# A change to a kernel

A Trainium2 kernel in raw Bass. Each change is traced through the code before it is run; then its result is given, and at the end why.

## The inputs

From the reference program:

~~~python
kernel_name = 'mk_conv_attn_hybrid_d2_conv_nhwc1024_r4_ac42e3'
~~~

The reference program's inputs, by name, type and shape:

~~~text
x: float32 [16, 16, 16, 256]
L0_conv_t: float32 [16]
L0_conv_weights1: float32 [16, 16, 16, 2]
L0_conv_ke_weights: float32 [4, 8, 32]
L0_conv_ke_bias: float32 [1, 1, 32]
L1_attn_W_q: float32 [256, 256]
L1_attn_W_k: float32 [256, 256]
L1_attn_W_v: float32 [256, 256]
L1_attn_W_o: float32 [256, 256]
L1_ffn_router_w: float32 [256, 8]
L1_ffn_w_fc: float32 [8, 256, 1024]
L1_ffn_w_proj: float32 [8, 1024, 256]
~~~

## The kernel

This version passes the check below. Parts that the changes do not touch are left out, as marked.

~~~python
from contextlib import ExitStack
import numpy as np
import concourse.bass as bass
from concourse import mybir
F32 = mybir.dt.float32
BF16 = mybir.dt.bfloat16
F32R = mybir.dt.float32r
I32 = mybir.dt.int32
ALU = mybir.AluOpType
ACT = mybir.ActivationFunctionType
AX_X = mybir.AxisListType.X
P = 128
B, HT, WI, D = 16, 16, 16, 256
TOK = B * HT * WI
SEQ = HT * WI
NT = TOK // P
DH = D // P
MODES = 16
MC = 2 * MODES
NG = WI * MC // P
HEADS, MIDCH = 4, 32
CHUNKS = 4
CB = B // CHUNKS
CT = CB * DH
GN_EPS, LN_EPS = 1e-5, 1e-5
E, DFF = 8, 1024
# ... lines 27 to 30 left out
PT = NT // PAIRS
WHERE = 64
# ... lines 33 to 44 left out
PI_LOW = 3.1415925
def two_pi_parts():
    parts, rest = [], TWO_PI
    for _ in range(3):
        step = 2.0 ** (np.floor(np.log2(rest)) - 8)
        parts.append(float(np.floor(rest / step) * step))
# ... lines 51 to 57 stand in the diff
    return [a[:, int(end - n):int(end)] for end, n in zip(ends, parts)]
def constants():
    l = np.arange(D)
    x = np.arange(MODES)
    angle = 2 * np.pi * np.outer(l, x) / D
    dft = np.stack([np.cos(angle), -np.sin(angle)], axis=-1).reshape(D, MC)
    weight = np.where(x == 0, 1.0, 2.0)[:, None] / D
    idft = np.stack([np.cos(angle.T) * weight, -np.sin(angle.T) * weight], axis=1).reshape(MC, D)
    same_mode = np.repeat(np.repeat(np.eye(MODES), 2, 0), 2, 1)
    c, c2 = np.arange(MC)[:, None] % 2, np.arange(MC)[None, :] % 2
    sign_r = np.where((c == 1) & (c2 == 0), -1.0, 1.0)
    sign_i = np.where((c == 0) & (c2 == 1), 1.0, -1.0)
    masks = np.stack([same_mode * sign_r, same_mode * sign_i, same_mode * (c == 0)], axis=1)
    masks = np.tile(masks, (4, 1, 1))
    q, k = np.arange(P)[:, None], np.arange(P)[None, :]
    causal = np.where(k <= q, 0.0, MASKED)
    half = MIDCH // 2
    steps = -np.float32(np.log(10000.0)) * np.arange(half, dtype=np.float32) / np.float32(half)
    freqs = np.exp(steps.astype(np.float64)).astype(np.float32)
    angles = np.stack([np.tile(freqs, 2), np.repeat([1.0, 0.0], half), np.repeat([0.0, 1.0], half)], axis=1)
    f = np.float32
    fill = np.zeros((P, 2, ROW), np.float32)
    fill.view(np.int32)[:, :, ROW_ID] = TOK + np.arange(2)[None, :] * P + np.arange(P)[:, None]
    ids = (np.arange(NT)[None, :] * P + np.arange(P)[:, None]).astype(np.int32)
    experts = np.stack([np.tile(E - np.arange(E), (P, PT, 1)), np.tile(REGION * np.arange(E), (P, PT, 1))], axis=1)
# ... lines 83 to 89 stand in the diff
def hybrid_block(nc, x_tok_d, x_ch_d, time_in_d, conv_in_d, w_in_d, attn_in_d, w_ffn_d, c_ident_d, c_idft_d, c_fill_d,
                 c_ids_d, c_numbers_d, out_d, slots_d):
    with ExitStack() as ctx:
        start = -(-nc.sbuf_base // 32) * 32
        ctx.enter_context(nc.sbuf_tensor("arena", [P, nc.sbuf_usable_end - start - 64], mybir.dt.uint8))
        filled = {}
# ... lines 96 to 113 left out
        def at(name, shape, dt=F32):
            return place("attention", name, shape, dt)
        def cv(name, shape, dt=F32):
            return place("conv", name, shape, dt)
# ... lines 118 to 121 left out
        def sem(name):
            return ctx.enter_context(nc.semaphore(name))
# ... lines 124 to 129 left out
        add_id = place("always", "add_id", [P, 2], I32)
        xc = cv("xc", [P, DH, TOK])
        time_in = cv("time_in", [MIDCH, sum(TIME_PARTS)])
        temb_rw, temb_iw, angles, t_row = split(time_in[:, :], TIME_PARTS)
        conv_in = cv("conv_in", [P, sum(CONV_PARTS)])
        mixr_w, mixi_w, masks, dft, group, bias = split(conv_in[:, :], CONV_PARTS)
# ... lines 136 to 141 stand in the diff
        mix_r = cv("mix_r", [P, NG, WI, MODES, 2])
        mix_i = cv("mix_i", [P, NG, WI, MODES, 2])
        mix_abs = cv("mix_abs", [P, WI, MODES, 2])
        sq = cv("sq", [P, NG * WI, 2])
        wsq = cv("wsq", [P, NG * WI])
        wabs = cv("wabs", [P, NG * WI])
        wabs_sum = cv("wabs_sum", [P, WI])
        ang = cv("ang", [MIDCH, 4, HT])
        emb = cv("emb", [MIDCH, HT])
        temb = cv("temb", [P, 2, HT])
        tsq = cv("tsq", [P, 2, HT])
        tpow = cv("tpow", [P, HT])
# ... lines 154 to 170 stand in the diff
        experts = experts.rearrange("p (n t e) -> p n t e", n=2, t=PT)
        router = router.rearrange("p (h e) -> p h e", h=DH)
        causal_16 = at("causal_16", [P, P], BF16)
        ident_16 = at("ident_16", [P, P], BF16)
        spec_parts = at("spec_parts", [3 * MC, SEQ], F32R)
        idft_parts = at("idft_parts", [3 * MC, D], F32R)
# ... lines 177 to 179 left out
        spec = at("spec", [MC, TOK])
        qk_w = at("qk_w", [P, DH, D])
        vo_w = at("vo_w", [P, DH, D])
# ... lines 183 to 187 left out
        xn_t = at("xn_t", [P, DH, SEQ])
        xn2_t = at("xn2_t", [P, DH, SEQ])
        g_t = at("g_t", [P, DH, SEQ])
# ... lines 191 to 207 left out
        before = at("before", [P, PT, E])
# ... lines 209 to 213 left out
        counts = at("counts", [P, 4, E])
# ... lines 215 to 228 left out
        psT1, psT2, psG, psV, psS, psP, psO, psI = banks = [ps(n) for n in (
            "psT1", "psT2", "psG", "psV", "psS", "psP", "psO", "psI")]
        ld_emb, ld_qkvo, ld_conv, ld_attn, ld_ident, ld_idft = (
            sem(n) for n in ("ld_emb", "ld_qkvo", "ld_conv", "ld_attn", "ld_ident", "ld_idft"))
        ld_x = [sem("ld_x_first"), sem("ld_x_rest")]
        ld_xc = [sem(f"ld_xc{c}") for c in range(CHUNKS)]
        emb_step, emb_ready, sin_ready, temb_mm, temb_step, temb_ready = (
            sem(n) for n in ("emb_step", "emb_ready", "sin_ready", "temb_mm", "temb_step", "temb_ready"))
# ... lines 237 to 244 stand in the diff
            sem(n) for n in ("spec_upper", "spec_upper_act", "idft_mm", "x1_ready", "xn_ready"))
        stats_ready, mv_ready, var_ready, rs_ready, shift_ready = (
            [sem(f"{n}{norm}") for norm in (1, 2)] for n in ("stats_ready", "mv_ready", "var_ready", "rs_ready", "shift_ready"))
        t1_mm, xnt_ready, g_mm, gt_ready, v_mm, v_ready, s_mm = (
            sem(n) for n in ("t1_mm", "xnt_ready", "g_mm", "gt_ready", "v_mm", "v_ready", "s_mm"))
        mask_ready, nmax_ready, probs_ready, pt_mm, pt_ready, pv_mm, rinv_ready = (
            sem(n) for n in ("mask_ready", "nmax_ready", "probs_ready", "pt_mm", "pt_ready", "pv_mm", "rinv_ready"))
        x2_ready, xn2_ready, t2_mm, xn2t_ready, r_mm, logits_ready = (
            sem(n) for n in ("x2_ready", "xn2_ready", "t2_mm", "xn2t_ready", "r_mm", "logits_ready"))
        power_ready = sem("power_ready")
        ld_route, ld_numbers, ids_ready, pick_step, ones_ready = (
            sem(n) for n in ("ld_route", "ld_numbers", "ids_ready", "pick_step", "ones_ready"))
        pool_passed, dve_passed, sp_passed, act_passed = (
            sem(n) for n in ("pool_passed", "dve_passed", "sp_passed", "act_passed"))
        top_step, gap_ready, ratio_ready, weights_ready, before_ready = (
            sem(n) for n in ("top_step", "gap_ready", "ratio_ready", "weights_ready", "before_ready"))
        where_mm, where_read, slot_step, slot_ready, x2_stored = (
            sem(n) for n in ("where_mm", "where_read", "slot_step", "slot_ready", "x2_stored"))
        scattered_early, scattered_ending = sem("scattered_early"), sem("scattered_ending")
        spec_lower = sem("spec_lower")
        wabs_summed, exp_loaded = sem("wabs_summed"), sem("exp_loaded")
        need_step, slots_complete, late_ready = sem("need_step"), sem("slots_complete"), sem("late_ready")
        rows_ready = sem("rows_ready")
        counts_mm, plan_step, plan_ready, filled_up, idle_stored = (
            sem(n) for n in ("counts_mm", "plan_step", "plan_ready", "filled_up", "idle_stored"))
        ld_w = sem("ld_w")
        xg_loaded, xg_t_mm, x_hi_ready, x_lo_ready, meta_read, up_mm, gelu_done, h_hi_ready, h_ready = (
            sem(n) for n in ("xg_loaded", "xg_t_mm", "x_hi_ready", "x_lo_ready", "meta_read", "up_mm", "gelu_done", "h_hi_ready", "h_ready"))
        fc_hi_ready, fc_lo_ready, pj_hi_ready, pj_lo_ready, down_mm, y_ready, id_ready, y_added = (
            sem(n) for n in ("fc_hi_ready", "fc_lo_ready", "pj_hi_ready", "pj_lo_ready", "down_mm", "y_ready", "id_ready", "y_added"))
# ... lines 275 to 280 stand in the diff
            return not isinstance(b, int) or b > 0
        def weights_in(eng, e):
            if e:
                eng.wait_ge(ld_w, 16 * e)
            eng.dma_start(w_ffn[:, (e + LATE) % E, :], w_ffn_d[e]).then_inc(ld_w, 16)
        def slots_there(eng):
# ... lines 287 to 320 left out
        def _(sp):
            sp.dma_start(time_in[:, :], time_in_d).then_inc(ld_emb, 16)
            sp.dma_start(conv_in[:, :], conv_in_d).then_inc(ld_conv, 16)
            for c in range(CHUNKS):
                n = TOK // CHUNKS
                sp.dma_start(xc[:, :, c * n:(c + 1) * n],
                             x_ch_d.rearrange("(h p) n -> p h n", p=P)[:, :, c * n:(c + 1) * n]).then_inc(ld_xc[c], 16)
            sp.dma_start(w_in[:, :, :, :], w_in_d).then_inc(ld_qkvo, 16)
            sp.dma_start(attn_in[:, :], attn_in_d).then_inc(ld_attn, 16)
            sp.dma_start(ident[:, :], c_ident_d).then_inc(ld_ident, 16)
            sp.dma_start(idft[:, :], c_idft_d).then_inc(ld_idft, 16)
            for n, at in enumerate((slice(0, NT // 4), slice(NT // 4, NT))):
                sp.dma_start(x[:, at, :], x_tok_d.rearrange("(n p) d -> p n d", p=P)[:, at, :]).then_inc(ld_x[n], 16)
            for dst, src in ((ids[:, :], c_ids_d), (fill[:, :, :], c_fill_d)):
                sp.dma_start(dst, src).then_inc(ld_route, 16)
            sp.dma_start(numbers[:, :, :], c_numbers_d).then_inc(ld_numbers, 16)
            sp.wait_ge(ld_route, 16 * 2)
            sp.dma_start(slots_d[IDLE_ROW:IDLE_ROW + GS].rearrange("(s p) r -> p s r", p=P), fill[:, :, :]).then_inc(idle_stored, 16)
            sp.dma_start(out_d[TOK:TOK + GS].rearrange("(s p) d -> p s d", p=P), fill[:, :, 0:D]).then_inc(x2_stored, 16)
            sp.wait_ge(mix_mm, NG)
            sp.wait_ge(qkvo_mm, 2)
            sp.wait_ge(exp_loaded, 1)
            sp.wait_ge(spec_ready, WI)
            for e in range(E - LATE):
                weights_in(sp, e)
            with sp.Fori(0, B) as b:
                sp.wait_ge(x2_ready, b * 2 + 2)
                sp.dma_start(out_d[bass.ds(b * SEQ, SEQ)].rearrange("(s p) d -> p s d", p=P),
                             x[:, bass.ds(b * 2, 2), :]).then_inc(x2_stored, 16)
            sp.wait_ge(plan_ready, 2)
            for e in range(E):
                at_row = sp.value_load(tail[0:1, e:e + 1], min_val=e * REGION, max_val=e * REGION + TOK)
                sp.dma_start(slots_d[bass.ds(at_row, GS)].rearrange("(s p) r -> p s r", p=P),
                             fill[:, :, :]).then_inc(filled_up, 16)
            after_attention(sp)
            slots_there(sp)
            sp.wait_ge(idle_stored, 16)
            sp.wait_ge(meta_read, 2)
            sp.wait_ge(xg_t_mm, 1)
            load_group(sp, 1)
            sp.wait_ge(late_ready, 1)
            for n in range(LATE):
                if n < LATE - 1:
                    behind = sp.value_load(late_need[0:1, n:n + 1], min_val=16, max_val=16 * LATE_BEHIND[n])
                    sp.wait_ge(xg_loaded, behind)
                    sp.sem_inc(sp_passed, 1)
                else:
                    sp.wait_ge(xg_loaded, 16 * LATE_BEHIND[n])
                weights_in(sp, E - LATE + n)
            sp.wait_ge(y_added, 32 * GROUPS)
        @block.gpsimd
        def _(pool):
# ... lines 373 to 390 stand in the diff
            pool.wait_ge(mix_built, 2 * NG + 1)
            nc.gpsimd.tensor_copy(idft_parts[2 * MC:, :], idft[:, :]).then_inc(idft_ready, 1)
            pool.wait_ge(idft_ready, 1)
            nc.gpsimd.tensor_tensor(idft_parts[MC:2 * MC, :], idft[:, :], idft_parts[0:MC, :].bitcast(F32),
                                    ALU.subtract).then_inc(idft_ready, 1)
            pool.wait_ge(idft_ready, 2)
            def gate():
                pool.sem_inc(pool_passed, 1)
            def rsqrt(b, norm):
                t = NORM_TILES[norm]
                pool.wait_ge(var_ready[norm], b + 1)
                nc.gpsimd.tensor_tensor(rs[:, t], rs[:, t], power[:, t], ALU.pow).then_inc(rs_ready[norm], 1)
            def split_spec(b):
                this = spec[:, bass.ds(b * SEQ, SEQ)]
                pool.wait_ge(idft_mm, b)
                gate()
                nc.gpsimd.tensor_copy(spec_parts[0:MC, :], this).then_inc(spec_upper, 1)
                pool.wait_ge(spec_upper, b + 1)
                gate()
                nc.gpsimd.tensor_tensor(spec_parts[2 * MC:, :], this, spec_parts[0:MC, :].bitcast(F32),
                                        ALU.subtract).then_inc(spec_lower, 1)
                pool.wait_ge(spec_lower, b + 1)
                gate()
            def scatter(b, s, n):
# ... lines 415 to 419 left out
                nc.gpsimd.indirect_dma_start(
                    slots_d, bass.IndirectOffsetOnAxis(ap=slot[:, j, n, t % PT:t % PT + 1], axis=0), rows[:, t, :],
# ... lines 422 to 440 left out
            def add(g):
# ... lines 442 to 449 left out
                for s in range(2):
                    nc.gpsimd.indirect_dma_start(
                        out_d, bass.IndirectOffsetOnAxis(ap=add_id[:, s:s + 1], axis=0), y[:, s, :], None,
                        compute_op=ALU.add).then_inc(y_added, 16)
            def proj_lower(g):
                e = pool.value_load(table[0:1, 0, bass.ds(g, 1)], min_val=0, max_val=E - 1)
                for a in range(2):
                    pool.wait_ge(pj_hi_ready, g * 2 + a + 1)
                    nc.gpsimd.tensor_tensor(
                        pj_lo[:, 4 * a:4 * a + 4, :],
                        w_ffn[:, bass.ds(e, 1), (2 + a) * DFF:(3 + a) * DFF].rearrange("p a (c d) -> p (a c) d", d=D),
                        pj_hi[:, 4 * a:4 * a + 4, :].bitcast(F32), ALU.subtract).then_inc(pj_lo_ready, 1)
# ... lines 462 to 466 left out
            add(0)
            with pool.Fori(2, GROUPS) as g:
                proj_lower(g)
                add(g - 1)
            add(GROUPS - 1)
        @block.scalar
# ... lines 473 to 495 stand in the diff
                act.wait_ge(t1_mm, b + 1)
                if later(b):
                    act.wait_ge(s_mm, b)
                copy(xn_t[:, :, :], psT1[:, :], xnt_ready)
            def keys_in(b):
# ... lines 501 to 507 left out
            def probs_out(b):
# ... lines 509 to 511 left out
                copy(p_t[:, :], psP[:, 0:3 * P], pt_ready)
# ... lines 513 to 522 left out
            def softmax(b):
# ... lines 524 to 527 left out
                nc.scalar.activation(p_b[:, 0:P], psS[:, 0:P], ACT.Exp, bias=nmax[:, 0:1],
                                     accum_out=rsum[:, 0:1]).then_inc(probs_ready, 1)
                nc.scalar.activation(p_b[:, P:3 * P], psS[:, P:3 * P], ACT.Exp, bias=nmax[:, 1:2],
                                     accum_out=rsum[:, 1:2]).then_inc(probs_ready, 1)
            def upper_spec(b):
                act.wait_ge(idft_mm, b)
                copy(spec_parts[MC:2 * MC, :], spec[:, bass.ds(b * SEQ, SEQ)], spec_upper_act)
# ... lines 535 to 586 left out
            def x_upper(g):
# ... lines 588 to 590 left out
                copy(x_hi[:, :, :], psS[:, :], x_hi_ready)
# ... lines 592 to 594 left out
            def outputs(g):
# ... lines 596 to 598 left out
                for s, bank in enumerate((psP, psO)):
                    nc.scalar.activation(y[:, s, :], bank[:, 0:D], ACT.Copy,
# ... lines 601 to 634 left out
        def _(dve):
# ... lines 636 to 646 left out
            link(v.tensor_scalar(a, t_row[:, :], angles[:, 0:1], None, ALU.mult))
            link(v.tensor_scalar(turns, a, 1 / TWO_PI, MAGIC, ALU.mult, ALU.add))
            link(v.tensor_scalar(turns, turns, MAGIC, None, ALU.subtract))
            for turn in two_pi_parts():
                link(v.scalar_tensor_tensor(a, turns, -turn, a, ALU.mult, ALU.add))
            link(v.tensor_scalar(a, a, PI_LOW, -PI_LOW, ALU.min, ALU.max))
# ... lines 653 to 663 stand in the diff
                    v.tensor_scalar(temb[:, c, :], psT1[:, c * HT:(c + 1) * HT], bias[:, c:c + 1], None,
                                    ALU.add).then_inc(temb_step, 1)
                dve.wait_ge(temb_step, 2)
# ... lines 667 to 720 stand in the diff
            for g in range(NG):
                dve.wait_ge(dft_mm, g + 1)
                for z, c in ((zr, 0), (zi, 1)):
                    v.tensor_tensor(z[:, g, :, :], banks[g][:, 0:B * HT],
                                    temb[:, c:c + 1, :].broadcast_to([P, B, HT]), ALU.mult).then_inc(z_ready, 1)
            dve.wait_ge(inv_ready, 1)
            for o in range(WI):
                og, j = o // 4, o % 4
                if j == 0:
                    dve.wait_ge(mix_mm, og + 1)
                quarter = slice(32 * j, 32 * j + 32)
                v.tensor_tensor(spec[:, :].rearrange("p (b t o) -> p b t o", b=B, o=WI)[:, :, :, o],
                                banks[4 + og][quarter, 0:B * HT],
                                inv[quarter, og * HT:(og + 1) * HT].unsqueeze(1).broadcast_to([32, B, HT]),
                                ALU.mult).then_inc(spec_ready, 1)
            def tiles_of(b):
                return x[:, bass.ds(b * 2, 2), :]
            def conv_out(b):
                dve.wait_ge(idft_mm, b + 1)
                v.tensor_tensor(tiles_of(b), psI[:, :], tiles_of(b), ALU.add).then_inc(x1_ready, 1)
            def sums_inverse(b):
                dve.wait_ge(probs_ready, b * 2 + 2)
                v.reciprocal(rinv[:, :], rsum[:, :]).then_inc(rinv_ready, 1)
            def attn_out(b):
# ... lines 745 to 747 left out
                for s in range(2):
                    v.scalar_tensor_tensor(x_in[:, s, :], psO[:, s * D:(s + 1) * D], rinv[:, s:s + 1], x_in[:, s, :],
                                           ALU.mult, ALU.add).then_inc(x2_ready, 1)
            def variances(b, norm):
# ... lines 752 to 755 left out
                for n in range(t.start, t.stop):
                    ins = v.bn_aggr(mv[:, n, :], st[:, n, :])
                ins.then_inc(mv_ready[norm], 1)
                dve.wait_ge(mv_ready[norm], b + 1)
                v.tensor_scalar(rs[:, t], mv[:, t, 1], LN_EPS, None, ALU.add).then_inc(var_ready[norm], 1)
            def shifts(b, norm):
                t = NORM_TILES[norm]
                dve.wait_ge(rs_ready[norm], b + 1)
                v.scalar_tensor_tensor(shift[:, t], mv[:, t, 0], -1.0, rs[:, t], ALU.mult, ALU.mult).then_inc(shift_ready[norm], 1)
            def highest(b):
# ... lines 766 to 768 left out
                v.tensor_reduce(nmax[:, 0:1], psS[:, 0:P], AX_X, ALU.max, negate=True)
                v.tensor_reduce(nmax[:, 1:2], psS[:, P:3 * P], AX_X, ALU.max, negate=True).then_inc(nmax_ready, 1)
            def wide(a):
                return a.unsqueeze(2).broadcast_to([P, PT, E])
            def logits_in(b, half, where_too):
# ... lines 774 to 776 left out
                v.tensor_copy(logits[:, 2 * half:2 * half + 2, :], psT2[:, 0:2 * E]).then_inc(logits_ready, 1)
            def pick(j, choices):
# ... lines 779 to 786 left out
                for n in choices:
                    then(v.tensor_reduce(best[:, n, :], left, AX_X, ALU.max))
# ... lines 789 to 799 left out
                v.tensor_tensor(gap[:, :], best[:, 1, :], best[:, 0, :], ALU.subtract).then_inc(gap_ready, 1)
                assert count[0] == STEPS
            def count_picks(j):
                if later(j):
                    dve.wait_ge(where_mm, j)
                    v.tensor_tensor(before[:, 0], before[:, PT - 1], picked[:, PT - 1], ALU.add).then_inc(before_ready, 1)
# ... lines 806 to 808 left out
                v.tensor_tensor(picked[:, :, :], hot[:, 0], hot[:, 1], ALU.add).then_inc(before_ready, 1)
                for t in range(1, PT):
                    dve.wait_ge(before_ready, j * (PT + 1) + t + 1)
                    v.tensor_tensor(before[:, t], before[:, t - 1], picked[:, t - 1], ALU.add).then_inc(before_ready, 1)
            def weigh(j):
# ... lines 814 to 823 left out
                v.tensor_tensor(part[:, 0], hot[:, 0], wide(pick_w[:, 0, :]), ALU.mult).then_inc(pick_step, 1)
# ... lines 825 to 827 left out
                v.tensor_tensor(rows[:, j * PT:(j + 1) * PT, ROW_W:ROW_W + E], part[:, 0], part[:, 1], ALU.add).then_inc(weights_ready, 1)
                dve.wait_ge(weights_ready, j + 1)
            def find_slots(j):
                dve.wait_ge(where_mm, j + 1)
                v.tensor_tensor(where[:, :, :], counts_bank(j)[:, WHERE:WHERE + PT * E], experts[:, 1], ALU.add).then_inc(where_read, 1)
                dve.wait_ge(where_read, j + 1)
                for n in range(PICKS):
                    v.tensor_tensor(part[:, n], hot[:, n], where[:, :, :], ALU.mult).then_inc(slot_step, 1)
                dve.wait_ge(slot_step, j * 3 + 2)
                v.tensor_reduce(slot_f[:, :, :], part[:, :, :, :], AX_X, ALU.add).then_inc(slot_step, 1)
                dve.wait_ge(slot_step, j * 3 + 3)
                v.tensor_copy(slot[:, j], slot_f[:, :, :]).then_inc(slot_ready, 1)
            def need_of_first():
                v.tensor_scalar(need[:, :], where[:, 0, 0:1], float(GS), -1.0,
                                ALU.is_ge, ALU.mult).then_inc(need_step, 1)
                dve.wait_ge(need_step, 1)
                v.tensor_scalar(need[:, :], need[:, :], 2.0, None, ALU.add).then_inc(need_step, 1)
# ... lines 845 to 889 left out
            dve.wait_ge(spec_ready, WI)
            v.tensor_copy(spec_parts[0:MC, :], spec[:, 0:SEQ]).then_inc(spec_upper, 1)
            v.tensor_copy(spec_parts[MC:2 * MC, :], spec[:, 0:SEQ]).then_inc(spec_upper_act, 1)
            dve.wait_ge(spec_upper, 1)
            v.tensor_tensor(spec_parts[2 * MC:, :], spec[:, 0:SEQ], spec_parts[0:MC, :].bitcast(F32),
                            ALU.subtract).then_inc(spec_lower, 1)
# ... lines 896 to 918 left out
            step(v.tensor_reduce(plan[:, 0, :], past[:, :, :], AX_X, ALU.add))
            step(v.tensor_reduce(plan[:, 1, :], past_end[:, :, :], AX_X, ALU.max))
            step(v.tensor_tensor(plan[:, 1, :], numbers[:, :, 0], plan[:, 1, :], ALU.subtract))
            step(v.tensor_scalar(plan[:, 2, :], plan[:, 0, :], float(E), float(GS), ALU.is_lt, ALU.mult))
            step(v.tensor_tensor(plan[:, 1, :], plan[:, 1, :], plan[:, 2, :], ALU.mult))
            step(v.scalar_tensor_tensor(plan[:, 1, :], plan[:, 0, :], float(REGION), plan[:, 1, :], ALU.mult, ALU.add))
# ... lines 925 to 927 left out
            step(v.tensor_scalar(plan[:, 2, :], plan[:, 3, :], float(E - LATE), float(-E), ALU.is_ge, ALU.mult))
            step(v.scalar_tensor_tensor(plan[:, 2, :], plan[:, 3, :], float(LATE), plan[:, 2, :], ALU.add, ALU.add))
            step(v.tensor_copy(table[:, 0, :], plan[:, 2, :]))
            step(v.tensor_scalar(plan[:, 3, :], plan[:, 3, :], 16.0, 16.0, ALU.mult, ALU.add))
# ... lines 932 to 935 left out
            step(v.tensor_scalar(behind_f[:, :], behind_f[:, :], 16.0, None, ALU.mult))
# ... lines 937 to 939 left out
            def lower(out, whole, upper, done):
                v.tensor_tensor(out, whole, upper.bitcast(F32), ALU.subtract).then_inc(done, 1)
# ... lines 942 to 946 left out
            def x_lower(g):
                dve.wait_ge(x_hi_ready, g + 1)
                lower(x_lo[:, :, :], psS[:, :].rearrange("p (h n) -> p h n", h=DH), x_hi[:, :, :], x_lo_ready)
# ... lines 950 to 980 left out
        def _(pe):
            mm = nc.tensor.matmul
            pe.wait_ge(ld_emb, 16)
            pe.wait_ge(sin_ready, 1)
            mm(psT1[:, 0:HT], temb_rw[:, :], emb[:, :], start=True, stop=True)
            mm(psT1[:, HT:2 * HT], temb_iw[:, :], emb[:, :], start=True, stop=True).then_inc(temb_mm, 1)
# ... lines 987 to 1004 stand in the diff
                                     xc[:, hh, :].rearrange("p (n i) -> p i n", i=WI)[:, 4 * g + j, cols],
# ... lines 1006 to 1030 stand in the diff
                            pe.wait_ge(z_ready, 2 * g + n + 1)
                        ins = mm(banks[4 + og][:, 0:B * HT],
                                 w[:, g, og * 4:(og + 1) * 4].rearrange("p o x c -> p (o x c)"),
                                 z[:, g].rearrange("p b t -> p (b t)"), start=(g == 0 and n == 0),
                                 stop=(g == NG - 1 and n == 1))
                ins.then_inc(mix_mm, 1)
            pe.wait_ge(ld_attn, 16)
            pe.wait_ge(ld_ident, 16)
            pe.wait_ge(idft_ready, 2)
            def idft_of(b):
# ... lines 1041 to 1044 left out
                for s in range(2):
                    ins = mm(psI[:, s * D:(s + 1) * D], spec_parts[:, s * P:(s + 1) * P], idft_parts[:, :], start=True, stop=True)
                ins.then_inc(idft_mm, 1)
            def transposes(b, rows_in, bank, ready, done, bank_read, pairs_read=None):
# ... lines 1049 to 1053 left out
                for hh in range(DH):
                    for s in range(2):
                        ins = nc.tensor.transpose(bank[:, hh * SEQ + s * P:hh * SEQ + (s + 1) * P],
                                                  rows_in[:, s, hh * P:(hh + 1) * P], ident[:, :])
                ins.then_inc(done, 1)
            def query_keys(b):
# ... lines 1060 to 1062 left out
                for a in range(DH):
                    for hh in range(DH):
                        ins = mm(psG[:, a * SEQ:(a + 1) * SEQ], qk_w[:, hh, a * P:(a + 1) * P], xn_t[:, hh, :],
                                 start=(hh == 0), stop=(hh == DH - 1))
                ins.then_inc(g_mm, 1)
            def values(b):
# ... lines 1069 to 1071 left out
                for s in range(2):
                    for hh in range(DH):
                        ins = mm(psV[:, s * D:(s + 1) * D], xn_t[:, hh, s * P:(s + 1) * P], vo_w[:, hh, :],
                                 start=(hh == 0), stop=(hh == DH - 1))
                ins.then_inc(v_mm, 1)
            def route(b):
                pe.wait_ge(xn2t_ready, b + 1)
                for s in range(2):
                    for hh in range(DH):
                        ins = mm(psT2[:, s * E:(s + 1) * E], xn2_t[:, hh, s * P:(s + 1) * P],
                                 router[:, hh, :], start=(hh == 0), stop=(hh == DH - 1))
                ins.then_inc(r_mm, 1)
            def count_before(j):
# ... lines 1085 to 1088 left out
                bank = counts_bank(j)[:, WHERE:WHERE + PT * E]
                mm(bank, counting[:, 0, :], picked[:, :, :], start=True, stop=False)
                mm(bank, counting[:, 1, :], before[:, :, :], start=False, stop=True).then_inc(where_mm, 1)
            def scores(b):
# ... lines 1093 to 1095 left out
                for s in range(2):
                    block = psS[:, s * P:(2 * s + 1) * P]
                    q = [g_t[:, hh, s * P:(s + 1) * P] for hh in range(DH)]
                    keys = [xn_t[:, hh, 0:(s + 1) * P] for hh in range(DH)]
                    mm(block, q[0], keys[0], start=True, stop=False)
                    mm(block[:, s * P:(s + 1) * P], ident_16[:, :], causal_16[:, :], start=False, stop=False)
                    ins = mm(block, q[1], keys[1], start=False, stop=True)
                ins.then_inc(s_mm, 1)
            def probs_t(b):
# ... lines 1105 to 1107 left out
                for n in range(3):
                    ins = nc.tensor.transpose(psP[:, n * P:(n + 1) * P], p_b[:, n * P:(n + 1) * P], ident[:, :])
                ins.then_inc(pt_mm, 1)
            def attend(b):
                pe.wait_ge(pt_ready, b + 1)
                pe.wait_ge(v_ready, b + 1)
                if later(b):
                    pe.wait_ge(x2_ready, b * 2)
                mm(psO[:, 0:D], p_t[:, 0:P], v_b[:, 0, :], start=True, stop=True)
                mm(psO[:, D:2 * D], p_t[:, P:2 * P], v_b[:, 0, :], start=True, stop=False)
                mm(psO[:, D:2 * D], p_t[:, 2 * P:3 * P], v_b[:, 1, :], start=False, stop=True).then_inc(pv_mm, 1)
            def pe_slot(k):
# ... lines 1120 to 1128 stand in the diff
                    probs_t(k - 1)
                if on(k):
                    values(k)
                if on(k - 1):
                    attend(k - 1)
                if on(k - 2):
                    transposes(k - 2, rows[:, 2 * k - 4:2 * k - 2, :], psT2, xn2_ready, t2_mm, logits_ready,
                               min((k - 3) // 2, EARLY_PAIRS) if k >= 5 else None)
                if on(k):
                    scores(k)
                if on(k + 1):
                    transposes(k + 1, xn, psT1, xn_ready, t1_mm, xnt_ready)
                if on(k - 2):
# ... lines 1142 to 1150 stand in the diff
            pe.wait_ge(where_read, PAIRS)
            mm(psS[:, 0:E], counting[:, 1, :], before[:, 0], start=True, stop=True).then_inc(counts_mm, 1)
            def three(w_hi, w_lo, m_hi, m_lo):
                return (w_hi, m_hi), (w_hi, m_lo), (w_lo, m_hi)
            def x_transposes(g):
                pe.wait_ge(xg_loaded, g * 16 + 16)
                if later(g):
                    pe.wait_ge(x_lo_ready, g)
                for hh in range(DH):
                    for s in range(2):
                        ins = nc.tensor.transpose(psS[:, hh * GS + s * P:hh * GS + (s + 1) * P],
                                                  xg[:, s, hh * P:(hh + 1) * P], ident[:, :])
                ins.then_inc(xg_t_mm, 1)
            def up(g, par):
                pe.wait_ge(x_lo_ready, g + 1)
                pe.wait_ge(fc_lo_ready, g * 2 + 2)
                for f in range(FC):
# ... lines 1168 to 1171 left out
                    for w, m in three(fc_hi[par], fc_lo[par], x_hi, x_lo):
                        for hh in range(DH):
                            ins = mm(banks[c][:, (f % 2) * GS:(f % 2 + 1) * GS], w[:, hh, f * P:(f + 1) * P], m[:, hh, :],
# ... lines 1175 to 1178 left out
            def down(g):
                if later(g):
                    pe.wait_ge(y_ready, g * 2)
                for f in range(FC):
# ... lines 1183 to 1186 left out
                    for s, bank in enumerate((psP, psO)):
                        for n, (w, m) in enumerate(three(h_hi, h_lo, pj_hi, pj_lo)):
                            ins = mm(bank[:, 0:D], w[:, f, s * P:(s + 1) * P], m[:, f, :],
# ... lines 1190 to 1199 left out
def laid_out(i):
    f = {n: np.asarray(a) for n, a in i.items()}
    flat = f["x"].reshape(TOK, D)
    w = f["L0_conv_weights1"]
    swapped = w[..., ::-1]
    mixr = np.stack([w, swapped], axis=3)
    mixi = np.stack([swapped, w], axis=3)
    def rows(a):
        return np.ascontiguousarray(a.transpose(0, 2, 3, 1, 4).reshape(NG, P, WI, 2).transpose(1, 0, 2, 3))
    ke = f["L0_conv_ke_weights"]
    temb_w = []
    for c in range(2):
        full = np.zeros((HEADS, MIDCH // HEADS, HEADS, MODES, 2), ke.dtype)
        for hd in range(HEADS):
            full[hd, :, hd] = ke[hd, :, c::2, None]
        temb_w.append(full.reshape(MIDCH, P))
    kb = f["L0_conv_ke_bias"].reshape(MODES, 2)
    bias = np.broadcast_to(kb[None, :, None, :], (4, MODES, 2, 2)).reshape(P, 2)
# ... lines 1218 to 1245 left out
~~~

## The check

Each version is built for the chip and then run in the instruction-level simulator with its race detector on. The run must end, and the outputs must be finite and agree with the reference within bounds. A version can fail by a data race, a semaphore race, a deadlock, NaN or inf, wrong values, a read of memory that it has not written, or a refusal by the build. The simulator fills memory that was never written with NaN and refuses most reads of bytes that still belong to an earlier tile.

## Change 1, to the kernel above

~~~diff
--- before.py
+++ after.py
@@ -51,7 +51,7 @@
         rest -= parts[-1]
     return parts + [float(np.float32(rest))]
 TIME_PARTS = (P, P, 3, HT)
-CONV_PARTS = (NG * WI * 2, NG * WI * 2, 3 * MC, DH * MC, P, 2)
+CONV_PARTS = (NG * WI * 2, NG * WI * 2, 3 * MC, DH * MC, 2 * P, 2)
 ATTN_PARTS = (P, P, 2 * P, 2 * PT * E, DH * E)
 def split(a, parts):
     ends = np.cumsum(parts)
@@ -83,7 +83,7 @@
     counting = np.stack([np.triu(np.ones((P, P)), 1), np.ones((P, P))], axis=1)
     numbers = np.broadcast_to(np.arange(GROUPS)[None, :, None], (P, GROUPS, E))
     return {
-        "dft": dft.astype(f), "masks": masks.astype(f), "group": np.kron(np.eye(P // 8), np.full((8, 8), 1 / 8)).astype(f),
+        "dft": dft.astype(f), "masks": masks.astype(f), "group": np.concatenate([np.kron(np.eye(P // 8), np.full((8, 8), 1 / n)) for n in (16, 8 * SEQ)], axis=1).astype(f),
         "angles": angles.astype(f), "causal": causal.astype(f), "counting": counting.astype(f), "experts": experts.astype(f),
         "ident": np.eye(P, dtype=f), "idft": idft.astype(f), "fill": fill, "ids": ids, "numbers": numbers.astype(f),
     }
@@ -136,6 +136,7 @@
         mixr_w, mixi_w = (a.rearrange("p (g o c) -> p g o c", g=NG, o=WI) for a in (mixr_w, mixi_w))
         masks = masks.rearrange("p (n m) -> p n m", n=3)
         dft = dft.rearrange("p (h m) -> p h m", h=DH)
+        group = group.rearrange("p (n q) -> p n q", n=2)
         idft = cv("idft", [MC, D])
         w_in = cv("w_in", [P, 4, DH, D])
         wq, wk, wv, wo_t = (w_in[:, n] for n in range(4))
@@ -154,17 +155,15 @@
         tabs = cv("tabs", [P, HT])
         inv = cv("inv", [P, NG * HT])
         gst = cv("gst", [P, CHUNKS, CT, 6])
-        gmv = cv("gmv", [P, CHUNKS, CT, 2])
-        ggm = cv("ggm", [P, CHUNKS, CT, 2])
+        gmu = cv("gmu", [P, CHUNKS, CT])
         gsq = cv("gsq", [P, CHUNKS, CT])
         gvar = cv("gvar", [P, CHUNKS, CT])
-        gsd = cv("gsd", [P, CHUNKS, CT])
         grs = cv("grs", [P, CHUNKS, CT])
         gnb = cv("gnb", [P, CHUNKS, CT])
         zr = at("zr", [P, NG, B, HT])
         zi = at("zi", [P, NG, B, HT])
         x = at("x", [P, NT, D])
-        power = at("power", [P, 4])
+        power = at("power", [P, 8])
         attn_in = at("attn_in", [P, sum(ATTN_PARTS)])
         ident_in, causal, counting, experts, router = split(attn_in[:, :], ATTN_PARTS)
         counting = counting.rearrange("p (n q) -> p n q", n=2)
@@ -237,8 +236,8 @@
         mix_built, wabs_step, wabs_ready, norm_mm, inv_step, inv_ready = (
             sem(n) for n in ("mix_built", "wabs_step", "wabs_ready", "norm_mm", "inv_step", "inv_ready"))
         qkvo_mm, qkvo_ready = sem("qkvo_mm"), sem("qkvo_ready")
-        gn_step, gn_stats, gn_mm, gn_var, gn_sd, gn_rs, gn_done, gn_done_dve = (
-            sem(n) for n in ("gn_step", "gn_stats", "gn_mm", "gn_var", "gn_sd", "gn_rs", "gn_done", "gn_done_dve"))
+        gn_raw, gn_stats, gn_mm, gn_sq, gn_var, gn_inv, gn_rs, gn_done, gn_done_dve = (
+            sem(n) for n in ("gn_raw", "gn_stats", "gn_mm", "gn_sq", "gn_var", "gn_inv", "gn_rs", "gn_done", "gn_done_dve"))
         dft_mm, z_ready, mix_mm, spec_ready = (sem(n) for n in ("dft_mm", "z_ready", "mix_mm", "spec_ready"))
         idft_step, idft_ready = sem("idft_step"), sem("idft_ready")
         spec_upper, spec_upper_act, idft_mm, x1_ready, xn_ready = (
@@ -275,6 +274,9 @@
         def gn_tile(c, n):
             at = (c * CB + n // DH) * SEQ
             return xc[:, n % DH, at:at + SEQ]
+        def gn_bank(c):
+            return (psS, psP)[c % 2]
+        GN_BY_DVE = 6
         def on(b):
             return not isinstance(b, int) or 0 <= b < B
         def later(b):
@@ -373,18 +375,31 @@
             nc.gpsimd.memset(power[:, :], -0.5).then_inc(power_ready, 1)
             pool.wait_ge(power_ready, 1)
             pool.sem_inc(slots_complete, 1)
+            pool.wait_ge(emb_ready, 1)
             pool.wait_ge(ld_conv, 16)
-            for src, dst, m in ((mixr_w, mix_r, 0), (mixi_w, mix_i, 1)):
-                for g in range(NG):
-                    nc.gpsimd.tensor_tensor(
-                        dst[:, g], src[:, g].unsqueeze(2).broadcast_to([P, WI, MODES, 2]),
-                        masks[:, m].rearrange("p (a x c) -> p a x c", a=1, c=2).broadcast_to([P, WI, MODES, 2]),
-                        ALU.mult).then_inc(mix_built, 1)
+            def mixing(src, dst, m, g):
+                nc.gpsimd.tensor_tensor(
+                    dst[:, g], src[:, g].unsqueeze(2).broadcast_to([P, WI, MODES, 2]),
+                    masks[:, m].rearrange("p (a x c) -> p a x c", a=1, c=2).broadcast_to([P, WI, MODES, 2]),
+                    ALU.mult).then_inc(mix_built, 1)
+            def inverse_root(c):
+                pool.wait_ge(gn_var, c + 1)
+                nc.gpsimd.tensor_tensor(grs[:, c, :], gvar[:, c, :], power[:, :], ALU.pow).then_inc(gn_inv, 1)
+            for g in range(NG):
+                mixing(mixr_w, mix_r, 0, g)
+            inverse_root(0)
+            for g in range(2):
+                mixing(mixi_w, mix_i, 1, g)
+            inverse_root(1)
+            for g in range(2, NG):
+                mixing(mixi_w, mix_i, 1, g)
+            inverse_root(2)
             pool.wait_ge(wabs_summed, 1)
             nc.gpsimd.tensor_tensor(
                 mix_abs[:, :], wabs_sum[:, :].rearrange("p (o x c) -> p o x c", x=1, c=1).broadcast_to([P, WI, MODES, 2]),
                 masks[:, 2].rearrange("p (a x c) -> p a x c", a=1, c=2).broadcast_to([P, WI, MODES, 2]),
                 ALU.mult).then_inc(mix_built, 1)
+            inverse_root(3)
             pool.wait_ge(ld_idft, 16)
             nc.gpsimd.tensor_copy(idft_parts[0:MC, :], idft[:, :]).then_inc(idft_step, 1)
             pool.wait_ge(idft_step, 1)
@@ -473,23 +488,22 @@
         def _(act):
             act.wait_ge(emb_ready, 1)
             nc.scalar.activation(emb[:, :], ang[:, 0, :], ACT.Sin).then_inc(sin_ready, 1)
-            act.wait_ge(wabs_step, 2)
-            nc.scalar.activation(wabs[:, :], wsq[:, :], ACT.Sqrt).then_inc(wabs_ready, 1)
             act.wait_ge(temb_step, 4)
             nc.scalar.activation(tabs[:, :], tpow[:, :], ACT.Sqrt).then_inc(temb_ready, 1)
             for c in range(CHUNKS):
-                act.wait_ge(gn_var, c + 1)
-                nc.scalar.activation(gsd[:, c, :], gvar[:, c, :], ACT.Sqrt).then_inc(gn_sd, 1)
+                if c == 2:
+                    act.wait_ge(wabs_step, 2)
+                    nc.scalar.activation(wabs[:, :], wsq[:, :], ACT.Sqrt).then_inc(wabs_ready, 1)
                 act.wait_ge(gn_rs, c + 1)
-                for n in range(CT if c < CHUNKS - 1 else CT // 2):
+                for n in range(CT if c < CHUNKS - 1 else CT - GN_BY_DVE):
                     tile = gn_tile(c, n)
                     nc.scalar.activation(tile, tile, ACT.Identity, scale=grs[:, c, n:n + 1],
                                          bias=gnb[:, c, n:n + 1]).then_inc(gn_done, 1)
+            for n, (w, bank) in enumerate(((qk_w, psO), (vo_w, psI))):
+                act.wait_ge(qkvo_mm, n + 1)
+                nc.scalar.activation(w[:, :, :], bank[:, :], ACT.Copy).then_inc(qkvo_ready, 1)
             act.wait_ge(temb_ready, 1)
             nc.scalar.activation(tpow[:, :], tabs[:, :], ACT.Exp, scale=-1.0).then_inc(exp_loaded, 1)
-            for n, (w, bank) in enumerate(((qk_w, psS), (vo_w, psP))):
-                act.wait_ge(qkvo_mm, n + 1)
-                nc.scalar.activation(w[:, :, :], bank[:, :], ACT.Copy).then_inc(qkvo_ready, 1)
             def copy(out, src, done, **kw):
                 nc.scalar.activation(out, src, ACT.Copy, **kw).then_inc(done, 1)
             def normed_in(b):
@@ -653,11 +667,15 @@
             link(v.scalar_tensor_tensor(near, a, -1.0, a, ALU.mult, ALU.min))
             link(v.tensor_scalar(near, near, np.pi / 2, angles[:, 2:3], ALU.add, ALU.mult))
             v.scalar_tensor_tensor(a, a, angles[:, 1:2], near, ALU.mult, ALU.add).then_inc(emb_ready, 1)
-            dve.wait_ge(ld_conv, 16)
-            flat = mixr_w[:, :, :, :].rearrange("p g o c -> p (g o) c")
-            v.tensor_tensor(sq[:, :, :], flat, flat, ALU.mult).then_inc(wabs_step, 1)
-            dve.wait_ge(wabs_step, 1)
-            v.tensor_tensor(wsq[:, :], sq[:, :, 0], sq[:, :, 1], ALU.add).then_inc(wabs_step, 1)
+            def wabs_squares():
+                dve.wait_ge(ld_conv, 16)
+                flat = mixr_w[:, :, :, :].rearrange("p g o c -> p (g o) c")
+                v.tensor_tensor(sq[:, :, :], flat, flat, ALU.mult).then_inc(wabs_step, 1)
+                dve.wait_ge(wabs_step, 1)
+                v.tensor_tensor(wsq[:, :], sq[:, :, 0], sq[:, :, 1], ALU.add).then_inc(wabs_step, 1)
+            def wabs_total():
+                dve.wait_ge(wabs_ready, 1)
+                v.tensor_reduce(wabs_sum[:, :], wabs[:, :].rearrange("p (g o) -> p o g", g=NG), AX_X, ALU.add).then_inc(wabs_summed, 1)
             def time_weights():
                 dve.wait_ge(temb_mm, 1)
                 for c in range(2):
@@ -667,54 +685,57 @@
                 v.tensor_tensor(tsq[:, :, :], temb[:, :, :], temb[:, :, :], ALU.mult).then_inc(temb_step, 1)
                 dve.wait_ge(temb_step, 3)
                 v.tensor_tensor(tpow[:, :], tsq[:, 0, :], tsq[:, 1, :], ALU.add).then_inc(temb_step, 1)
-            gn_steps = [0]
-            def gn_link(ins):
-                gn_steps[0] += 1
-                ins.then_inc(gn_step, 1)
-                dve.wait_ge(gn_step, gn_steps[0])
-            def gn_statistics(c):
+            def gn_statistics(c, tiles):
                 dve.wait_ge(ld_xc[c], 16)
-                for n in range(CT):
+                for n in tiles:
                     ins = v.bn_stats(gst[:, c, n, :], gn_tile(c, n))
-                gn_link(ins)
-            def gn_moments(c):
-                for n in range(CT):
-                    ins = v.bn_aggr(gmv[:, c, n, :], gst[:, c, n, :])
-                gn_link(ins)
-                mean, var = gmv[:, c, :, 0], gmv[:, c, :, 1]
-                gn_link(v.tensor_tensor(gsq[:, c, :], mean, mean, ALU.mult))
-                v.tensor_tensor(var, var, gsq[:, c, :], ALU.add).then_inc(gn_stats, 1)
+                if n == CT - 1:
+                    ins.then_inc(gn_raw, 1)
+            def gn_squares(c):
+                dve.wait_ge(gn_raw, c + 1)
+                means, counts = gst[:, c, :, 1:6:3], gst[:, c, :, 0:6:3]
+                v.tensor_tensor(counts, means, means, ALU.mult).then_inc(gn_stats, 1)
             def gn_variance(c):
                 dve.wait_ge(gn_mm, c + 1)
-                gn_link(v.tensor_copy(ggm[:, c, :, :], psO[:, 0:2 * CT]))
-                gn_link(v.tensor_tensor(gsq[:, c, :], ggm[:, c, :, 0], ggm[:, c, :, 0], ALU.mult))
-                gn_link(v.tensor_tensor(gvar[:, c, :], ggm[:, c, :, 1], gsq[:, c, :], ALU.subtract))
-                v.tensor_scalar(gvar[:, c, :], gvar[:, c, :], GN_EPS, None, ALU.add).then_inc(gn_var, 1)
-            def gn_scale(c):
-                dve.wait_ge(gn_sd, c + 1)
-                gn_link(v.reciprocal(grs[:, c, :], gsd[:, c, :]))
-                v.scalar_tensor_tensor(gnb[:, c, :], ggm[:, c, :, 0], -1.0, grs[:, c, :], ALU.mult, ALU.mult).then_inc(gn_rs, 1)
-            gn_statistics(0)
-            gn_moments(0)
-            dve.wait_ge(wabs_ready, 1)
-            v.tensor_reduce(wabs_sum[:, :], wabs[:, :].rearrange("p (g o) -> p o g", g=NG), AX_X, ALU.add).then_inc(wabs_summed, 1)
+                bank = gn_bank(c)
+                v.tensor_copy(gmu[:, c, :], bank[:, CT:2 * CT]).then_inc(gn_sq, 1)
+                dve.wait_ge(gn_sq, 2 * c + 1)
+                v.tensor_tensor(gsq[:, c, :], bank[:, CT:2 * CT], gmu[:, c, :], ALU.mult).then_inc(gn_sq, 1)
+                dve.wait_ge(gn_sq, 2 * c + 2)
+                v.scalar_tensor_tensor(gvar[:, c, :], bank[:, 0:CT], GN_EPS, gsq[:, c, :], ALU.add,
+                                       ALU.subtract).then_inc(gn_var, 1)
+            def gn_shift(c):
+                dve.wait_ge(gn_inv, c + 1)
+                v.scalar_tensor_tensor(gnb[:, c, :], gmu[:, c, :], -1.0, grs[:, c, :], ALU.mult, ALU.mult).then_inc(gn_rs, 1)
+            gn_statistics(0, range(CT))
+            gn_squares(0)
             time_weights()
+            gn_variance(0)
             for c in range(1, CHUNKS):
-                gn_statistics(c)
-                gn_variance(c - 1)
-                gn_moments(c)
-                gn_scale(c - 1)
+                gn_statistics(c, range(4))
+                if c > 1:
+                    gn_variance(c - 1)
+                else:
+                    gn_shift(0)
+                gn_statistics(c, range(4, CT))
+                gn_squares(c)
+                if c > 1:
+                    gn_shift(c - 1)
+                if c == 1:
+                    wabs_squares()
+                if c == 2:
+                    wabs_total()
             gn_variance(CHUNKS - 1)
+            gn_shift(CHUNKS - 1)
+            dve.wait_ge(gn_rs, CHUNKS)
+            for n in range(CT - GN_BY_DVE, CT):
+                tile = gn_tile(CHUNKS - 1, n)
+                v.tensor_scalar(tile, tile, grs[:, CHUNKS - 1, n:n + 1], gnb[:, CHUNKS - 1, n:n + 1], ALU.mult,
+                                ALU.add).then_inc(gn_done_dve, 1)
             dve.wait_ge(norm_mm, 1)
-            v.tensor_scalar(inv[:, :], psI[:, 0:NG * HT], 1e-12, 1.0, ALU.add, ALU.max).then_inc(inv_step, 1)
+            v.tensor_scalar(inv[:, :], psS[:, 2 * CT:2 * CT + NG * HT], 1e-12, 1.0, ALU.add, ALU.max).then_inc(inv_step, 1)
             dve.wait_ge(inv_step, 1)
             v.reciprocal(inv[:, :], inv[:, :]).then_inc(inv_ready, 1)
-            gn_scale(CHUNKS - 1)
-            dve.wait_ge(gn_rs, CHUNKS)
-            for n in range(CT // 2, CT):
-                tile = gn_tile(CHUNKS - 1, n)
-                v.tensor_scalar(tile, tile, ggm[:, CHUNKS - 1, n, 0:1], grs[:, CHUNKS - 1, n:n + 1], ALU.subtract,
-                                ALU.mult).then_inc(gn_done_dve, 1)
             dve.wait_ge(ld_attn, 16)
             v.tensor_copy(causal_16[:, :], causal).then_inc(mask_ready, 1)
             v.tensor_copy(ident_16[:, :], ident_in).then_inc(mask_ready, 1)
@@ -987,18 +1008,23 @@
             pe.wait_ge(ld_conv, 16)
             def group_means(c):
                 pe.wait_ge(gn_stats, c + 1)
-                if c:
-                    pe.wait_ge(gn_var, c)
-                mm(psO[:, 0:2 * CT], group[:, :], gmv[:, c, :, :], start=True, stop=True).then_inc(gn_mm, 1)
+                if c > 1:
+                    pe.wait_ge(gn_var, c - 1)
+                bank = gn_bank(c)
+                for n in range(2):
+                    mm(bank[:, 0:2 * CT], group[:, 0, :], gst[:, c, :, 3 * n:3 * n + 2].rearrange("p n k -> p k n"),
+                       start=(n == 0), stop=False)
+                mm(bank[:, 0:CT], group[:, 1, :], gst[:, c, :, 2], start=False, stop=False)
+                mm(bank[:, 0:CT], group[:, 1, :], gst[:, c, :, 5], start=False, stop=True).then_inc(gn_mm, 1)
             def fold(w, m, bank):
                 for a in range(DH):
                     for e in range(DH):
                         ins = mm(bank[:, a * D:(a + 1) * D], w[:, e, a * P:(a + 1) * P], m[:, e, :],
                                  start=(e == 0), stop=(e == DH - 1))
                 ins.then_inc(qkvo_mm, 1)
-            def spectra(half):
+            def spectra(half, groups=range(NG)):
                 cols = slice(half * SEQ // 2, (half + 1) * SEQ // 2)
-                for g in range(NG):
+                for g in groups:
                     for j in range(4):
                         for hh in range(DH):
                             ins = mm(banks[g][32 * j:32 * j + 32, cols], dft[:, hh, :],
@@ -1006,25 +1032,35 @@
                                      start=(hh == 0), stop=(hh == DH - 1))
                     if half:
                         ins.then_inc(dft_mm, 1)
-            for c in range(CHUNKS - 1):
-                group_means(c)
-            pe.wait_ge(mix_built, 2 * NG + 1)
-            pe.wait_ge(temb_ready, 1)
-            for og in range(NG):
-                ins = mm(psI[:, og * HT:(og + 1) * HT],
-                         mix_abs[:, og * 4:(og + 1) * 4].rearrange("p o x c -> p (o x c)"), tabs[:, :],
-                         start=True, stop=True)
-            ins.then_inc(norm_mm, 1)
-            group_means(CHUNKS - 1)
+            def norms():
+                pe.wait_ge(mix_built, 2 * NG + 1)
+                pe.wait_ge(temb_ready, 1)
+                pe.wait_ge(gn_var, 3)
+                for og in range(NG):
+                    ins = mm(psS[:, 2 * CT + og * HT:2 * CT + (og + 1) * HT],
+                             mix_abs[:, og * 4:(og + 1) * 4].rearrange("p o x c -> p (o x c)"), tabs[:, :],
+                             start=True, stop=True)
+                ins.then_inc(norm_mm, 1)
+            group_means(0)
+            group_means(1)
+            pe.wait_ge(ld_qkvo, 16)
+            fold(wq, wk, psO)
+            group_means(2)
+            fold(wv, wo_t, psI)
             pe.wait_ge(temb_step, 2)
             pe.wait_ge(gn_done, 2 * CT)
-            spectra(0)
-            pe.wait_ge(gn_done, 3 * CT + CT // 2)
-            pe.wait_ge(gn_done_dve, CT // 2)
+            spectra(0, range(0, 2))
+            group_means(CHUNKS - 1)
+            spectra(0, range(2, NG))
+            norms()
+            pe.wait_ge(gn_done, 4 * CT - GN_BY_DVE)
+            pe.wait_ge(gn_done_dve, GN_BY_DVE)
             spectra(1)
-            pe.wait_ge(gn_var, CHUNKS)
+            pe.wait_ge(gn_rs, CHUNKS)
             pe.wait_ge(inv_step, 1)
             for og in range(NG):
+                if og >= 2:
+                    pe.wait_ge(qkvo_ready, og - 1)
                 for g in range(NG):
                     for n, (w, z) in enumerate(((mix_r, zr), (mix_i, zi))):
                         if og == 0:
@@ -1120,9 +1156,6 @@
                 odd, j = k % 2, (k - 4) // 2
                 if on(k + 1):
                     idft_of(k + 1)
-                if k == -1:
-                    fold(wv, wo_t, psP)
-                    pe.wait_ge(qkvo_ready, 2)
                 if on(k):
                     query_keys(k)
                 if on(k - 1):
@@ -1142,9 +1175,6 @@
                     route(k - 2)
                 if not odd and on_pair(j):
                     count_before(j)
-            pe.wait_ge(ld_qkvo, 16)
-            pe.wait_ge(spec_ready, 4)
-            fold(wq, wk, psS)
             pe.wait_ge(mask_ready, 2)
             run_attention(pe, pe_slot)
             pe.wait_ge(plan_step, 1)
~~~

### Trace

1. Hunks in order.
- `CONV_PARTS`: the `group` part goes from P to 2*P columns; the `group` constant becomes two 128x128 blocks, scaled 1/16 and 1/(8*SEQ).
- `group` is viewed as [P, 2, P].
- `gmv`, `ggm` and `gsd` go, `gmu` comes, and `power` becomes [P, 8].
- Semaphores: `gn_step` and `gn_sd` go; `gn_raw`, `gn_sq` and `gn_inv` come.
- `gn_bank` alternates psS and psP; `GN_BY_DVE` = 6.
- Pool: waits `emb_ready`, interleaves `inverse_root(c)` with the mixing.
- Scalar: no GN square root, `wabs` moves to c == 2, weight copies now read psO and psI.
- Vector: split statistics, `gn_squares`, new variance and shift, last tiles by `gnb`, `inv` from psS.
- PE: four matmuls per `group_means`, earlier folds, split `spectra(0)`, `norms()` in psS, new mix waits.
- Attention: the fold, the wait `qkvo_ready` 2 and the wait `spec_ready` 4 go.

2. Constants and space. CB = 4, CT = 8, NG = 4. `conv_in` gains 128*4 = 512 B. `gmv` and `ggm` release 4*8*2*4 = 256 B each; `gsd` releases 128 B and `gmu` takes 128 B. The conv total changes by 0. `power` gains 16 B. The packing of `conv_in` in `laid_out` is in left-out lines; the new constant is [P, 256], matching the part. One semaphore is added net.

3. Are the statistics algebraically right? `bn_stats` writes six values, read here as (count, mean, count*var) for two halves; the Trainium skill does not say this layout. `means = gst[..., 1:6:3]` picks 1 and 4, `counts = 0:6:3` picks 0 and 3, and the counts become squared means. Matmul n=0 takes slots 0:2, n=1 takes 3:5, both through "p n k -> p k n": columns 0:8 are squared means, 8:16 means. Eight channels times two halves is 16, hence 1/16. Slots 2 and 5 are sums of squared deviations; divided by 8*256 they add the within-half variance. Columns 0:8 therefore hold E[x^2] and 8:16 the mean. `(bank + GN_EPS) - gsq` is variance plus epsilon. The pow with -0.5 gives the inverse root, and `gnb` = -mean*grs. The values agree.

4. In-place squares: is there a hazard? `gn_squares(c)` waits `gn_raw` c+1, incremented by the `bn_stats` with n == 7. For c=0 the range is 0..7; for c=1..3 the ranges are 0..3 (no increment) and 4..7 (increment). VectorE is strict FIFO by the Trainium skill's PSUM page, and the last statistic carries the increment. The write touches slots 0 and 3, the reads 1 and 4. `gn_stats` then releases PE. Closed.

5. PSUM accumulation. In a bank the first matmul has start=True over columns 0:16. The second adds there, the third and fourth add to 0:8 only. The skill's PSUM page says a matmul without `first_mm` adds where the bit is set, so each adds. Columns 8:16 never receive stop=True: is that harmful? The same page says `last_mm` has no observable effect and allows a synchronised read during a group; the reads follow `gn_mm`. Whether the builder tracks an unclosed group is not shown, so a small doubt stays.

6. Bank reuse. c=0 uses psS, c=1 psP, c=2 psS after `gn_var` 1, c=3 psP after `gn_var` 2. `gn_var` is on the last read of the bank: copy, multiply and final operation are ordered by `gn_sq` 2c+1 and 2c+2. For c=3 these are 7 and 8. `norms()` writes psS 16:80 after `gn_var` 3, so the c=2 read is finished; meanwhile DVE may read psP for c=3, another bank. `inv` reads psS[:, 16:80] after `norm_mm`, exactly the written columns. start=True there clears bits in psS but nothing later accumulates on the old columns.

7. Mix banks. og=0 writes psS after `inv_step` 1, the read of the norms. og=1 writes psP after `gn_rs` 4, later than `gn_var` 4. og=2 writes psO after `qkvo_ready` 1, og=3 writes psI after `qkvo_ready` 2. Each wait covers the last reader. The folds write psO and psI first, with nobody else there. `spectra` uses psT1..psV, and psT1 is protected by `temb_step` 2.

8. Operand legality. The Vector operations take psum plus `gmu` or `gsq` from SBUF: one PSUM tensor each, all fp32. Pool's pow takes `gvar`, `grs`, `power`, each [P, 8] in SBUF. `power` is filled by the memset and waited for with `power_ready` 1. The later `power[:, t]` in `rsqrt` is also indexed with the slice used for `rs`.

9. Deadlock walk. DVE: statistics 0, squares 0, `time_weights` (needs `temb_mm`, which needs `sin_ready`, both early), `gn_variance(0)` needs `gn_mm` 1. Pool reaches `inverse_root(0)` after four mixings and increments `gn_inv`. For c=1, `gn_shift(0)` passes, then squares 1 and `wabs_squares`. For c=2, `gn_variance(1)` needs `gn_mm` 2, given by PE right after `gn_stats` 2; `gn_shift(1)` needs `gn_inv` 2, after two more mixings. `wabs_total` needs `wabs_ready`: the scalar engine reaches c==2 after `gn_rs` 2, already issued by `gn_shift(1)`. For c=3, `gn_variance(2)` needs `gn_mm` 3; PE first folds wq, wk behind `ld_qkvo`, whose DMA has no wait on compute.

10. The tail. Before `group_means(3)` PE waits `gn_done` 16: the scalar engine gives 8 for c=0 and 8 for c=1. Those finish after `gn_rs` 2, no cycle. `gn_shift(3)` needs `gn_inv` 4; Pool must first pass `wabs_summed`, issued at c=2. `norms` needs `mix_built` 9: 4+4+1, all before `inverse_root(3)`. `norm_mm` needs nothing that DVE does afterwards. Closed.

11. Counts. Scalar tiles: 3*8 + 2 = 26, PE waits 4*8-6 = 26. DVE does n=2..7, six, PE waits 6. Tile sets are disjoint. `spectra(0)` reads the first 2048 tokens, chunks 0 and 1, each 1024 tokens. The scalar reads `grs` by way of `gn_inv`, `gn_shift`, `gn_rs`, so the Pool write is ordered.

12. Removed waits. `qk_w` and `vo_w` need `qkvo_ready` 2 before attention: PE now meets it at og=3. `spec_ready` 4 protected psS from the old fold; psS is next written in attention by `scores`. The first `idft_of(0)` waits are left out, but its operand `spec_parts` is written by DVE after `spec_ready` 16, and that same data must reach `scores` through `xn_t`. The order stands if those waits cover their operands, as the unchanged data flow requires.

13. Weight loads over conv space. SP waits `mix_mm` 4, `qkvo_mm` 2, `exp_loaded`, `spec_ready` 16. The Exp moved behind the weight copies, and `exp_loaded` still follows all scalar uses of `xc` and `wabs`. Pool's `gvar` reads reach SP through `gn_inv` and the DVE chain. Pool's reads of `idft` have no printed chain to SP; `idft` itself only moves by 512 B, and the placement is left out. The shared semaphores `gn_var`, `gn_inv`, `gn_rs` each have one incrementing engine, so no wait can be met by a foreign increment.

14. Weighing. No certain fault was met. The riskiest new access is the mix writing over psO and psI after the early folds, closed by `pe.wait_ge(qkvo_ready, og - 1)`. Residual doubts are the unclosed columns 8:16, the `bn_stats` layout and the unseen placement of `idft`. The forecast is a pass.

Verdict before the run: it passes the check (chance of passing: 86 in 100).

### Result

The version failed with a data race.

~~~text
RaceCondition: Single-core race (core 0)
WRITE(w_ffn_134) without proper synchronization with prior op READ(idft_59) which is Pool instruction #22, but this WRITE is only synchronized with Pool instructions through #19. The current op is SDMA packets on HWDGE queue of SP (qSPDynamicHW) engines 0,1,2,3,4,5,6,7,8,9,10,11,12,13,14,15 (#19 on engine 0).
Prior Instruction I-405 :  PL TensorTensor wait:S[idft_ready]>=1 out=[dt.float32r@idft_parts_89_set+8192:[[256, 32], [1, 256]]] in=[dt.float32@idft_59_set:[[256, 32], [1, 256]], dt.float32@idft_parts_89_set:[[256, 32], [1, 256]]] op=AluOpType.subtract  update:S[idft_ready]++1
Current Instruction I-176 :  SP DMACopy wait:S[ld_w]>=32 out=[dt.float32@w_ffn_134_set+20480:[[32768, 128], [1, 4096]]] in=[dt.float32@in_w_ffn_set+1048576:[[4096, 128], [1, 4096]]] queue=qSPDynamicHW mode=Copy oob_is_err=True cce_op=AluOpType.bypass single_packet=False ant_dge_precooked=True  update:S[ld_w]+=16
~~~

## Trying a fix

Step 13's missing chain is the fault: Pool #22, the subtract, reads `idft_59`; SP's third `weights_in` overwrites it, ordered only through #19, `inverse_root(3)`. Formerly `qkvo_mm` 2 followed PE's `idft_ready` 2; the earlier `fold(wv, wo_t, psI)` broke that, so SP must wait itself.

~~~diff
--- before.py
+++ after.py
@@ -343,4 +343,5 @@
             sp.wait_ge(qkvo_mm, 2)
             sp.wait_ge(exp_loaded, 1)
+            sp.wait_ge(idft_ready, 2)
             sp.wait_ge(spec_ready, WI)
             for e in range(E - LATE):
~~~

`idft_ready` reaches 2 only when the subtract completes, and Pool's own waits order both copies before it, so every `idft` read precedes the weight loads. Pool needs `ld_idft`, issued earlier by SP, and no weights, so no cycle arises. No space or count changes. The other conv readers remain covered by `mix_mm`, `qkvo_mm`, `exp_loaded` and `spec_ready`; a second fault in attention, hidden by the early stop, is the remaining risk. Chance of passing: 88 in 100.

The patched version passed the check.

The run confirms that SP's wait for `idft_ready` 2 clears the race and that no second fault follows in the simulator; the patched version was not run on a chip. The patch cures the fault and keeps the change whole. Standing before the loop, it also holds back the loads of e = 0 and 1, which were not reported. That the other conv readers are covered rests partly on left-out placements.

## Why change 1 failed

A DMA that reuses memory must be ordered after every read of the bytes it overlays; the race report sets this rule. Before the change, SP inherited that order through PE, whose folds both stood behind its wait on Pool.

A chip is exposed as well: the Trainium skill's overview page says engines synchronize only through semaphores. An early DMA could corrupt the lower inverse-DFT part, and also the parts that the two copies make if it landed before their reads. Whether timing would ever allow that is not run.

The trace in hindsight. Step 13 reached the place and let it go: "Pool's reads of `idft` have no printed chain to SP; `idft` itself only moves by 512 B, and the placement is left out." The small move was taken as reassurance, though a lost ordering does not depend on distance. The question of which wait had supplied the chain before was not asked.

Step 12 listed removed waits but treated `qkvo_ready` only as protection for `qk_w` and `vo_w`. It never asked what `sp.wait_ge(qkvo_mm, 2)` had implied for SP.

The printed lines gave enough to suspect it. `idft` is a `cv` buffer, SP's four waits stand directly before `weights_in`, and Pool's three `idft` reads come after `inverse_root(3)`. The exact overlap is unprinted, but an SP gate on conv-phase semaphores points to it.

Step 14 named the placement of `idft` as a residual doubt and still concluded "No certain fault was met". It called the mix writing over psO and psI the riskiest new access, while the access that failed was the weight load.

To carry over. When work that increments a semaphore moves ahead of a wait on its own engine, list every other engine that waits on that semaphore, directly or through a chain. Check that each still has an order after what the crossed wait guaranteed wherever its later accesses need it, above all before a DMA that reuses memory.
